# Attention Q/K L2 norms: the inverse square root moves from the Pool engine to the Vector engine, and the per-batch schedule is reordered on four engines

A Trainium2 kernel in raw Bass, reviewed for correctness before it was run.

## The reference

~~~python
import numpy as np
import jax
import jax.numpy as jnp
def _softmax(x, axis=-1):
    return jax.nn.softmax(x, axis=axis)
def _gelu(x):
    return jax.nn.gelu(x, approximate=True)
def _silu(x):
    return jax.nn.silu(x)
def _sigmoid(x):
    return jax.nn.sigmoid(x)
def _layernorm(x, axis=-1, eps=1e-05):
    m = jnp.mean(x, axis=axis, keepdims=True)
    v = jnp.var(x, axis=axis, keepdims=True)
    return (x - m) / jnp.sqrt(v + eps)
def _scatter_add(tgt, idx, src, axis=0):
    return tgt.at[idx].add(src)
def _segment_sum(src, seg, n):
    return jax.ops.segment_sum(src, seg, n)
kernel_name = 'mk_macaron_d1_jaxref_r8_d968ab'
def setup_inputs(seed: int=0):
    np.random.seed(seed)
    _w = jnp.asarray
    def _L0_attn_setup():
        import jax, jax.numpy as jnp
        import numpy as np
        D_MODEL = 128
        N_HEADS = 4
        N_KV_HEADS = 2
        HEAD_DIM = D_MODEL // N_HEADS
        N_REP = N_HEADS // N_KV_HEADS
        EPS_RMS = 1e-06
        EPS_NORM = 1e-12
        def _rmsnorm(x, w):
            var = jnp.mean(jnp.square(x), axis=-1, keepdims=True)
            return x * jax.lax.rsqrt(var + EPS_RMS) * w
        def _l2norm(x):
            n = jnp.sqrt(jnp.sum(jnp.square(x), axis=-1, keepdims=True))
            return x / jnp.maximum(n, EPS_NORM)
        key = jax.random.key(seed)
        ks = jax.random.split(key, 8)
        B, L = (2, 512)
        s = 0.02
        return {'x': jax.random.normal(ks[0], (B, L, D_MODEL), dtype=jnp.float32), 'norm_w': jnp.ones((D_MODEL,), dtype=jnp.float32), 'Wq': jax.random.normal(ks[1], (D_MODEL, N_HEADS * HEAD_DIM), dtype=jnp.float32) * s, 'Wk': jax.random.normal(ks[2], (D_MODEL, N_KV_HEADS * HEAD_DIM), dtype=jnp.float32) * s, 'Wv': jax.random.normal(ks[3], (D_MODEL, N_KV_HEADS * HEAD_DIM), dtype=jnp.float32) * s, 'Wo': jax.random.normal(ks[4], (N_HEADS * HEAD_DIM, D_MODEL), dtype=jnp.float32) * s, 'gate': jnp.asarray(0.1, dtype=jnp.float32), 'log_temperature': jnp.asarray(np.log(10.0), dtype=jnp.float32)}
    _L0_attn_in = _L0_attn_setup()
    def _L0_ffn_setup():
        import jax, jax.numpy as jnp
        import numpy as np
        DIM = 128
        HIDDEN = 384
        SCALE = 1.0 / 127.0
        def _dequant(w_int, dtype):
            return w_int.astype(dtype) * jnp.asarray(SCALE, dtype)
        key = jax.random.key(seed)
        k_x, k_g, k_u, k_d = jax.random.split(key, 4)
        x = jax.random.normal(k_x, (4, 256, DIM), dtype=jnp.float32)
        w_gate = jax.random.randint(k_g, (HIDDEN, DIM), -127, 128, dtype=jnp.int32)
        w_up = jax.random.randint(k_u, (HIDDEN, DIM), -127, 128, dtype=jnp.int32)
        w_down = jax.random.randint(k_d, (DIM, HIDDEN), -127, 128, dtype=jnp.int32)
        return {'x': x, 'w_gate': w_gate, 'w_up': w_up, 'w_down': w_down}
    _L0_ffn_in = _L0_ffn_setup()
    _d = {'L0_attn_x': _L0_attn_in['x'], 'L0_attn_norm_w': _L0_attn_in['norm_w'], 'L0_attn_Wq': _L0_attn_in['Wq'], 'L0_attn_Wk': _L0_attn_in['Wk'], 'L0_attn_Wv': _L0_attn_in['Wv'], 'L0_attn_Wo': _L0_attn_in['Wo'], 'L0_attn_gate': _L0_attn_in['gate'], 'L0_attn_log_temperature': _L0_attn_in['log_temperature'], 'L0_ffn_w_gate': _L0_ffn_in['w_gate'], 'L0_ffn_w_up': _L0_ffn_in['w_up'], 'L0_ffn_w_down': _L0_ffn_in['w_down']}
    _x0 = _d['L0_attn_x']
    _d['L0_attn_x'] = jax.random.normal(jax.random.fold_in(jax.random.key(seed), 1), (8, 1024, 128), dtype=_x0.dtype)
    del _x0
    return _d
def reference(L0_attn_x, L0_attn_norm_w, L0_attn_Wq, L0_attn_Wk, L0_attn_Wv, L0_attn_Wo, L0_attn_gate, L0_attn_log_temperature, L0_ffn_w_gate, L0_ffn_w_up, L0_ffn_w_down):
    def _L0_attn_ref(x, norm_w, Wq, Wk, Wv, Wo, gate, log_temperature):
        import jax, jax.numpy as jnp
        import numpy as np
        D_MODEL = 128
        N_HEADS = 4
        N_KV_HEADS = 2
        HEAD_DIM = D_MODEL // N_HEADS
        N_REP = N_HEADS // N_KV_HEADS
        EPS_RMS = 1e-06
        EPS_NORM = 1e-12
        def _rmsnorm(x, w):
            var = jnp.mean(jnp.square(x), axis=-1, keepdims=True)
            return x * jax.lax.rsqrt(var + EPS_RMS) * w
        def _l2norm(x):
            n = jnp.sqrt(jnp.sum(jnp.square(x), axis=-1, keepdims=True))
            return x / jnp.maximum(n, EPS_NORM)
        B, L, D = x.shape
        h = _rmsnorm(x, norm_w)
        q = (h @ Wq).reshape(B, L, N_HEADS, HEAD_DIM).transpose(0, 2, 1, 3)
        k = (h @ Wk).reshape(B, L, N_KV_HEADS, HEAD_DIM).transpose(0, 2, 1, 3)
        v = (h @ Wv).reshape(B, L, N_KV_HEADS, HEAD_DIM).transpose(0, 2, 1, 3)
        if N_REP > 1:
            k = jnp.repeat(k, N_REP, axis=1)
            v = jnp.repeat(v, N_REP, axis=1)
        q = _l2norm(q)
        k = _l2norm(k)
        scale = jnp.exp(log_temperature)
        attn = jnp.einsum('bhqd,bhkd->bhqk', q, k) * scale
        causal = jnp.tril(jnp.ones((L, L), dtype=bool))
        attn = jnp.where(causal, attn, -jnp.inf)
        attn = jax.nn.softmax(attn, axis=-1)
        out = jnp.einsum('bhqk,bhkd->bhqd', attn, v).transpose(0, 2, 1, 3).reshape(B, L, D)
        out = out @ Wo
        return x + gate * out
    def _L0_ffn_ref(x, w_gate, w_up, w_down):
        import jax, jax.numpy as jnp
        import numpy as np
        DIM = 128
        HIDDEN = 384
        SCALE = 1.0 / 127.0
        def _dequant(w_int, dtype):
            return w_int.astype(dtype) * jnp.asarray(SCALE, dtype)
        wg = _dequant(w_gate, x.dtype)
        wu = _dequant(w_up, x.dtype)
        wd = _dequant(w_down, x.dtype)
        gate = jnp.einsum('bsd,hd->bsh', x, wg)
        up = jnp.einsum('bsd,hd->bsh', x, wu)
        h = jax.nn.silu(gate) * up
        return jnp.einsum('bsh,dh->bsd', h, wd)
    x = L0_attn_x
    x = x + 0.5 * _L0_ffn_ref(_layernorm(x, axis=-1), L0_ffn_w_gate, L0_ffn_w_up, L0_ffn_w_down)
    x = x + _L0_attn_ref(_layernorm(x, axis=-1), L0_attn_norm_w, L0_attn_Wq, L0_attn_Wk, L0_attn_Wv, L0_attn_Wo, L0_attn_gate, L0_attn_log_temperature)
    x = x + 0.5 * _L0_ffn_ref(_layernorm(x, axis=-1), L0_ffn_w_gate, L0_ffn_w_up, L0_ffn_w_down)
    return x
_drawn_inputs = setup_inputs
def setup_inputs(seed=0):
    import zlib
    import numpy as np
    out = dict(_drawn_inputs(seed))
    spreads = {'L0_attn_norm_w': (1.0, 0.6)}
    factors = {'L0_attn_Wq': 64.0, 'L0_attn_Wk': 64.0, 'L0_attn_Wv': 64.0, 'L0_attn_Wo': 64.0}
    for name, (base, spread) in spreads.items():
        noise = np.random.default_rng([zlib.crc32(name.encode()), seed]).standard_normal(out[name].shape)
        drawn = base * np.exp(spread * noise) if base else spread * noise
        out[name] = jnp.asarray(drawn.astype(out[name].dtype))
    for name, factor in factors.items():
        out[name] = (out[name] * factor).astype(out[name].dtype)
    return out
~~~

## The kernel before

This version passed the check below.

Parts that the change does not touch are left out, as marked.

~~~python
import concourse.bass as bass
from concourse import mybir
from contextlib import ExitStack
dt = mybir.dt
ALU = mybir.AluOpType
ACT = mybir.ActivationFunctionType
AXX = mybir.AxisListType.X
def macaron_kernel(nc, x, norm_w, wq, wk, wv, wo, gate, log_temp, w_gate, w_up, w_down, out):
    f32, f16, bf16, i32 = dt.float32, dt.float16, dt.bfloat16, dt.int32
    P = 128
    B, L, D = x.shape
    HID = w_gate.shape[0]
    NJ = HID // P
    DQ, DK = wq.shape[1], wk.shape[1]
    HD = 32
    NH, NKV = DQ // HD, DK // HD
    NQK = NH + NKV
    TPC = 4
    CH = TPC * P
    NT = B * L // P
    NC = NT // TPC
    TPB = L // P
    QCS = L // CH
    LN_EPS, RMS_EPS, L2_MIN = 1e-5, 1e-6, 1e-12
    QSCALE = 64.0
    HOT = 32.0
    MASKED = -3e38
# ... lines 28 to 30 left out
    with ctx:
        def sb(name, shape, d=f32):
            return ctx.enter_context(nc.sbuf_tensor(name, shape, d))
        def sem(name):
            return ctx.enter_context(nc.semaphore(name))
        X = sb("X", [P, NT, D])
        ident16 = sb("ident16", [P, P], f16)
        ident32 = sb("ident32", [P, P])
        causal = sb("causal", [P, P], bf16)
        ones32 = sb("ones32", [P, HD])
        eps_ln = sb("eps_ln", [P, TPC])
        eps_rms = sb("eps_rms", [P, TPC])
        one = sb("one", [P, TPC])
        minus = sb("minus", [P, TPC])
        nhalf = sb("nhalf", [P, TPC * NQK])
        w_int = sb("w_int", [P, 3 * NJ, P], i32)
        w_flt = sb("w_flt", [P, 3 * NJ, P])
        w_nat = sb("w_nat", [P, 2, 3 * NJ, P], f16)
        WT = sb("WT", [P, 2, 3 * NJ, P], f16)
        qkvo = sb("qkvo", [P, DQ + 2 * DK + D])
        QKVO = sb("QKVO", [P, 2, DQ + 2 * DK + D], f16)
        NQKV = DQ + 2 * DK
        normw = sb("normw", [P, 1])
        colmax = sb("colmax", [P, 4])
        m4 = sb("m4", [4, 4])
        pw = sb("pw", [P, 4])
        ipw = sb("ipw", [P, 4])
        lomax = sb("lomax", [P, 1])
        lo1 = sb("lo1", [1, 1])
        loflag = sb("loflag", [1, 1], i32)
        hotflag = sb("hotflag", [1, 1], i32)
        k_silu = sb("k_silu", [P, 1])
        k_isilu = sb("k_isilu", [P, 1])
# ... lines 64 to 70 left out
        MV = [sb(f"MV{i}", [P, TPC, 2]) for i in range(2)]
        RS = [sb(f"RS{i}", [P, TPC]) for i in range(2)]
        NM = [sb(f"NM{i}", [P, TPC]) for i in range(2)]
        NB = [sb(f"NB{i}", [P, TPC]) for i in range(2)]
        XN = [sb(f"XN{i}", [P, TPC, P]) for i in range(2)]
        XT = [sb(f"XT{i}", [P, 2, CH], f16) for i in range(2)]
        NW = 1
        WD = sb("WD", [P, NW, P])
        SG = sb("SG", [P, NJ, CH])
        H = [sb(f"H{i}", [P, NJ, CH]) for i in range(2)]
        HH = [sb(f"HH{i}", [P, NJ - NW, CH], f16) for i in range(2)]
        HL = [sb(f"HL{i}", [P, NJ - NW, CH], f16) for i in range(2)]
        AMV = [sb(f"AMV{i}", [P, TPC, 2]) for i in range(2)]
        AN = [sb(f"AN{i}", [P, TPC, P]) for i in range(2)]
        AS = [sb(f"AS{i}", [P, 2, TPC, P], f16) for i in range(2)]
        rv = [sb(f"rv{i}", [P, TPC]) for i in range(2)]
        RMS = [sb(f"RMS{i}", [P, TPC]) for i in range(2)]
        A1 = [sb(f"A1{i}", [P, TPC]) for i in range(2)]
        B1 = [sb(f"B1{i}", [P, TPC]) for i in range(2)]
        SQ = sb("SQ", [P, TPC, NQK * HD])
        SS = [sb(f"SS{i}", [P, TPC, NQK]) for i in range(2)]
        R = [sb(f"R{i}", [P, TPC, NQK]) for i in range(2)]
        QN = [sb(f"QN{i}", [P, TPC, NQK, HD]) for i in range(2)]
        ST = [sb(f"ST{i}", [P, NQK, TPC, 4, HD], f16) for i in range(2)]
        QKT = [sb(f"QKT{i}", [P, QCS, NQK, CH], f16) for i in range(2)]
        V = [sb(f"V{i}", [P, TPB, NQKV]) for i in range(2)]
        PT = [sb(f"PT{i}", [P, NH, CH]) for i in range(2)]
        PVS = sb("PVS", [P, 2, CH])
        RD = sb("RD", [P, CH])
        MX = sb("MX", [P, 2, TPC, NH])
        MN = sb("MN", [P, TPC, NH])
        bridge = sb("bridge", [P, 1])
        ON = sb("ON", [P, CH])
        OH = sb("OH", [P, CH], f16)
        OL = sb("OL", [P, CH], f16)
        ps = ctx.enter_context(nc.psum_tensor("ps", [P, 8, CH], f32))
        bank = [ps[:, 2 * i:2 * i + 2, :] for i in range(4)]
        G, U = ps[:, 0:NJ, :], ps[:, NJ:2 * NJ, :]
        XP = bank[3][:, 0, :]
        DN = bank[3][:, 1, :].rearrange("p (t d) -> p t d", t=TPC)
        SCORES = bank[0:2]
        PVD = bank[2][:, :, :]
        MB = [bank[3][:, i, :] for i in range(2)]
        w_bank = [bank[2][:, 0, :], bank[2][:, 1, :], bank[0][:, 1, :]]
        s_xin = [sem(f"s_xin{i}") for i in range(2)]
        (s_w, s_wo_in, s_one, s_wready, s_wprep, s_wt, s_wpe, s_kact, s_const) = [sem("s_" + n) for n in (
            "w", "wo_in", "one", "wready", "wprep", "wt", "wpe", "kact", "const")]
        (s_stat, s_rstd, s_xn, s_xp, s_xh, s_xl, s_gate, s_up, s_silu, s_h, s_hh, s_hl, s_dn,
         s_res, s_out, s_wd) = [sem("s_" + n) for n in (
            "stat", "rstd", "xn", "xp", "xh", "xl", "gate", "up", "silu", "h", "hh", "hl", "dn",
            "res", "out", "wd")]
        (a_stat, a_rstd, a_coef, a_xn, a_y, a_xh, a_xl, a_sq, a_ss, a_r, a_qn, a_hi, a_h2, a_lo, a_full,
         a_free, a_cp, a_s, a_exp, a_pv, a_pvc, a_rd, a_on, a_oh, a_ol, a_mx) = [sem("a_" + n) for n in (
            "stat", "rstd", "coef", "xn", "y", "xh", "xl", "sq", "ss", "r", "qn", "hi", "h2", "lo",
            "full", "free", "cp", "s", "exp", "pv", "pvc", "rd", "on", "oh", "ol", "mx")]
        d_x, d_t, d_u = [[sem(f"{n}{i}") for i in range(2)] for n in ("d_x", "d_t", "d_u")]
        block = ctx.enter_context(nc.Block())
        def drive(eng, step, n, head, tail):
            for i in range(head):
                step(i, i)
            with eng.Fori(0, (n - head - tail) // 2) as it:
                for u in range(2):
                    step(head + u, it * 2 + (head + u))
            for i in range(n - tail, n):
                step(i, i)
        def pipeline(eng, ops, early=(), after={}):
            lo, hi = min(o for o, _ in ops), max(o for o, _ in ops)
            first = 2 - lo
            first += (NC - hi - first) % 2
            def step(k, c):
                for off, op in ops:
                    if 0 <= k + off < NC and (op, k + off) not in early:
                        op(k + off, c + off)
            for i in range(-hi, first):
                step(i, i)
            with eng.Fori(0, (NC - hi - first) // 2) as it:
                for u in range(2):
                    step(first + u, it * 2 + (first + u))
            for i in range(NC - hi, NC - lo):
                step(i, i)
                if i in after:
                    after[i]()
        def tiles(c):
            return X[:, bass.ds(c * TPC, TPC), :] if not isinstance(c, int) else \
                X[:, c * TPC:(c + 1) * TPC, :]
        def tile(c, t):
            if isinstance(c, int):
                return X[:, c * TPC + t, :]
            return X[:, bass.ds(c * TPC + t, 1), :].rearrange("p t d -> p (t d)")
        def ffn_dve(e, ph, when, after={}):
            def stats(k, c):
                if ph == 0:
                    e.wait_ge(s_xin[k % 2], (c - k % 2) * 8 + 16)
# ... lines 164 to 182 left out
            def hidden(k, c):
# ... lines 184 to 188 left out
                e.scalar_tensor_tensor(H[k % 2][:, :, :], SG[:, :, :], k_isilu[:, 0:1], U,
                                       ALU.mult, ALU.mult).then_inc(s_h, 1)
            def residual(k, c):
                e.wait_ge(s_dn, c + NC * ph + 1)
                e.scalar_tensor_tensor(tiles(c), DN, k_ffn[:, 0:1], tiles(c),
                                       ALU.mult, ALU.add).then_inc(s_res, 1)
            stages = (stats, sums_there, aggregate)
            early = [[(op, 0) for op in stages], [(op, 1) for op in stages]]
# ... lines 197 to 206 left out
        def ffn_pool(e, ph, when, after={}):
            def rstd(k, c):
                g = c + NC * ph
                e.wait_ge(s_stat, 2 * g + 2)
# ... lines 211 to 232 left out
        def ffn_act(e, ph, when, after={}):
            def normalise(k, c):
                g = c + NC * ph
                e.wait_ge(s_rstd, 4 * g + 4)
# ... lines 237 to 241 left out
                i.then_inc(s_xn, 1)
            def x_hi(k, c):
                g = c + NC * ph
                e.wait_ge(s_xp, g + 1)
# ... lines 246 to 263 left out
        def ffn_pe(e, ph, low, when=1):
# ... lines 265 to 290 left out
            def down(k, c):
                g = c + NC * ph
                e.wait_ge(s_hl, g + 1)
                if k >= 1 or ph:
                    e.wait_ge(s_res, g)
                if ph == 0 and k == 0:
                    e.wait_ge(s_wd, 1)
                passes = [(hp, wp, j) for hp, wp in [(0, 0), (1, 0)] + [(0, 1)] * low
                          for j in range(NW, NJ)]
                for a, (hp, wp, j) in enumerate(passes):
                    for t in range(TPC):
                        e.matmul(DN[:, t, :],
                                 (HH, HL)[hp][k % 2][:, j - NW, t * P:(t + 1) * P],
                                 WT[:, wp, 2 * NJ + j, :], start=a == 0 and t == 0,
                                 stop=False, skip_group_check=True)
                for j in range(NW):
                    for t in range(TPC):
                        i = e.matmul(DN[:, t, :], H[k % 2][:, j, t * P:(t + 1) * P], WD[:, j, :],
                                     start=False, stop=j == NW - 1, skip_group_check=True)
                i.then_inc(s_dn, 1)
            early = [(x_t, 0)]
            if when == 0:
                x_t(0, 0)
                return
            pipeline(e, [(1, gate_), (-1, down), (1, up), (3, x_t)], early)
        groups = [(qc, i) for qc in range(QCS) for i in range(TPC * (qc + 1))]
        NG = len(groups)
        G0 = TPC
        USES = {1: [("qkv", 0, 0), ("qkv", 0, 1)], 2: [("qkv", 1, 0), ("qkv", 1, 1)],
                3: [("wo", 1)], 8: [("rows", 0), ("wo", 0)], 11: [("rows", 1)]}
        MOVED = {1: [], 2: [], 3: USES[1], 4: USES[2]}
        FIRST = [("qkv", h, c) for h in range(2) for c in range(2)] + [("rows", 0)]
        LATE = [("rows", 1)]
        def row_uses(half):
            return [("m", half, h, t, kb) for h in range(NH) for t in range(TPC)
                    for kb in range(half + 1)]
        def bank_uses(shift):
            def planned(us):
                return [v for u in us
                        for v in ([u] if u[0] != "rows" else row_uses(u[1]) if shift else [])]
            def uses_in(k, g):
                us = MOVED.get(g, USES.get(g, [])) if k == 0 else USES.get(g, [])
                return planned([u for u in us if not (u[0] != "wo" and k == B - 1)
                                and not (u == ("wo", 1) and k == 0)])
            seq = [(None, u) for u in planned(FIRST) + planned(LATE)] + \
                  [(k, u) for k in range(B) for g in range(NG) for u in uses_in(k, g)] + \
                  [(B, ("wo", 1))]
            reads = {a_cp: 0, a_free: 0}
            USE = {}
            for n, (k, u) in enumerate(seq):
                s = a_cp if u[0] == "qkv" else a_free
                reads[s] += 1
                USE[k, u] = (n, s, reads[s])
            in_batch = [u for g in range(NG) for u in uses_in(1, g)]
            PER = {a_cp: sum(u[0] == "qkv" for u in in_batch),
                   a_free: sum(u[0] != "qkv" for u in in_batch), a_full: len(in_batch)}
            def at_batch(s, k, b, v):
                return v if k is None or isinstance(b, int) else v + (b - k) * PER[s]
            def await_full(e, k, b, u):
                n = USE[k, u][0]
                e.wait_ge(a_full, at_batch(a_full, k, b, n + 1))
                return MB[n % 2]
            def await_read(e, k, b, u):
# ... lines 354 to 359 left out
        def att_pe(e, shift):
            uses_in, _, await_read, seq, USE = bank_uses(shift)
            def scores(k, b, g, hp):
                qc, i = groups[g]
                n = width(g)
                G = b * NG + g
                if k * NG + g >= 1:
                    e.wait_ge(a_exp, 2 * G + hp - 1)
                if hp == 0 and i == 0:
                    e.wait_ge((d_u if shift else d_t)[qc], b * 16 + 16)
                diag = i >= TPC * qc
                for h in range(2):
                    o = SCORES[hp][:, h, 0:n]
                    i_ = e.matmul(o, QKT[k % 2][:, i // TPC, NH + hp, i % TPC * P:(i % TPC + 1) * P],
                                  QKT[k % 2][:, qc, 2 * hp + h, CH - n:CH], start=True, stop=True)
                if diag:
                    for h in range(2):
# ... lines 377 to 379 left out
            def weigh(k, b, g):
                qc, i = groups[g]
                n = width(g)
                G = b * NG + g
# ... lines 384 to 399 left out
            def use(k, b, u):
# ... lines 401 to 429 left out
                else:
                    e.wait_ge(a_ol, rb * 2 + u[1] + 1)
                    for t in range(TPC):
                        for a, (o_, wp) in enumerate([(OH, 0), (OL, 0), (OH, 1)]):
                            i_ = e.matmul(MB[q][:, t * P:(t + 1) * P], o_[:, t * P:(t + 1) * P],
                                          QKVO[:, wp, NQKV:], start=a == 0, stop=a == 2)
                i_.then_inc(a_full, 1)
            first = [u for k, u in seq if k is None and u[:2] != ("m", 1)]
            late = [u for k, u in seq if k is None and u not in first]
# ... lines 439 to 459 left out
        def att_act(e, shift, first=None):
            _, await_full, await_read, _, _ = bank_uses(shift)
            def exps(k, b, g):
                n = width(g)
                G = b * NG + g
                for hp in range(2):
                    e.wait_ge(a_s, 2 * G + hp + 1)
                    if hp == 0 and k * NG + g >= 2:
                        e.wait_ge(a_pv, G - 1)
                    e.activation(PT[g % 2][:, 2 * hp:2 * hp + 2, 0:n], SCORES[hp][:, :, 0:n], ACT.Exp,
                                 scale=k_exp[:, 0:1]).then_inc(a_exp, 1)
            def x_hi(m, half):
                e.wait_ge(a_xn, m + 1)
                if m is not half:
                    e.wait_ge(d_x[half], (m - half) * 8)
                e.activation(AS[half][:, 0, :, :], AN[half][:, :, :], ACT.Copy).then_inc(a_xh, 1)
            def qkv_out(kk, m, k, b, half):
                for c in range(2):
                    src = await_full(e, k, b, ("qkv", half, c))
                    t0 = half * TPC + 2 * c
                    e.activation(V[kk % 2][:, t0:t0 + 2, :], src.rearrange("p (t n) -> p t n", t=2),
                                 ACT.Copy).then_inc(a_cp, 1)
                await_read(e, k, b, ("qkv", half, 1))
                t0 = half * TPC
                if not (isinstance(m, int) and m < 1):
                    e.wait_ge(a_ss, 2 * m - 1)
                e.activation(SQ[:, :, :], V[kk % 2][:, t0:t0 + TPC, 0:DQ + DK], ACT.Square)\
                    .then_inc(a_sq, 1)
            def stack_hi(m, half):
                e.wait_ge(a_qn, m + 1)
                if not (isinstance(m, int) and m < 2):
                    e.wait_ge((d_u if shift else d_t)[half], (m - half) * 8)
                e.activation(ST[half][:, :, :, 0, :].rearrange("p h t d -> p t h d"),
                             QN[half][:, :, :, :], ACT.Copy).then_inc(a_hi, 1)
            def o_hi(m):
                e.wait_ge(a_on, m + 1)
                e.activation(OH[:, :], ON[:, :], ACT.Copy).then_inc(a_oh, 1)
            def pv_out(m, G, first=False):
                e.wait_ge(a_pv, G)
                if not first:
                    e.wait_ge(a_on, m)
                for i in range(2):
                    e.activation(PVS[:, i, :], PVD[:, i, :], ACT.Copy).then_inc(a_pvc, 1)
            if first is not None:
                x_hi(first[1], first[1])
                return
            for half in range(2):
                qkv_out(0, half, None, None, half)
            stack_hi(0, 0)
            exps(0, 0, 0)
            stack_hi(1, 1)
            def step(k, b):
                m0 = 2 * (b + 1)
                for g in range(NG):
                    if g == 0 and k >= 1:
                        pv_out(b * 2 - 1, b * NG)
                    if g == G0:
                        pv_out(b * 2, b * NG + G0, k == 0)
                    if g + 1 < NG:
                        exps(k, b, g + 1)
                    elif k + 1 < B:
                        exps(k + 1, b + 1, 0)
                    if g == 2 and k >= 1:
                        o_hi(b * 2 - 1)
                    if g == 6:
                        o_hi(b * 2)
                    if k + 1 < B:
                        if k == 0 and g == 1:
                            for half in range(2):
                                x_hi(2 + half, half)
                        g_ = g - 2 if k == 0 else g
                        if g_ in (1, 2):
                            qkv_out(k + 1, m0 + (g_ == 2), k, b, int(g_ == 2))
                        if g in (5, 7):
                            stack_hi(m0 + (g == 7), int(g == 7))
                    if k + 2 < B and g in (9, 10):
                        x_hi(m0 + 2 + (g == 10), int(g == 10))
            drive(e, step, B, 1, 3)
            pv_out(B * 2 - 1, B * NG)
            ffn_act(e, 1, 0)
            o_hi(B * 2 - 1)
        def att_pool(e, first=None):
            def rstds(m, half):
                e.wait_ge(a_stat, 2 * m + 2)
                if not (isinstance(m, int) and m < 2):
                    e.wait_ge(a_y, m - 1)
                e.tensor_tensor(rv[half][:, :], AMV[half][:, :, 1], eps_ln[:, :], ALU.add).then_inc(a_coef, 1)
                e.wait_ge(a_coef, 5 * m + 1)
                e.tensor_tensor(RMS[half][:, :], rv[half][:, :], eps_rms[:, :], ALU.mult).then_inc(a_coef, 1)
                e.wait_ge(a_coef, 5 * m + 2)
                e.tensor_tensor(RMS[half][:, :], RMS[half][:, :], AMV[half][:, :, 1], ALU.add)
                e.tensor_tensor(rv[half][:, :], rv[half][:, :], nhalf[:, 0:TPC], ALU.pow).then_inc(a_coef, 1)
                e.wait_ge(a_coef, 5 * m + 3)
                e.tensor_tensor(RMS[half][:, :], RMS[half][:, :], nhalf[:, 0:TPC], ALU.pow).then_inc(a_rstd, 1)
                e.tensor_tensor(A1[half][:, :], rv[half][:, :], one[:, :], ALU.add).then_inc(a_coef, 1)
                e.tensor_tensor(B1[half][:, :], rv[half][:, :], AMV[half][:, :, 0], ALU.mult).then_inc(a_coef, 1)
            def x_lo(m, half):
                e.wait_ge(a_xh, m + 1)
                e.tensor_tensor(AS[half][:, 1, :, :], AN[half][:, :, :], AS[half][:, 0, :, :],
                                ALU.subtract).then_inc(a_xl, 1)
            def norms(m, half):
                e.wait_ge(a_ss, 2 * m + 2)
                if not (isinstance(m, int) and m < 2):
                    e.wait_ge(a_qn, m - 1)
                e.tensor_tensor(R[half][:, :, :], SS[half][:, :, :],
                                nhalf[:, :].rearrange("p (t h) -> p t h", t=TPC), ALU.pow)\
                    .then_inc(a_r, 1)
            def stack_lo(m, half):
                e.wait_ge(a_hi, m + 1)
                qn = QN[half].rearrange("p t h d -> p h t d")
                e.tensor_tensor(ST[half][:, 0:NH, :, 2, :], qn[:, 0:NH, :, :],
                                ST[half][:, 0:NH, :, 0, :], ALU.subtract)
                e.tensor_tensor(ST[half][:, NH:NQK, :, 1, :], qn[:, NH:NQK, :, :],
                                ST[half][:, NH:NQK, :, 0, :], ALU.subtract).then_inc(a_lo, 1)
            def o_lo(m):
                e.wait_ge(a_oh, m + 1)
                e.tensor_tensor(OL[:, :], ON[:, :], OH[:, :], ALU.subtract).then_inc(a_ol, 1)
            if first is not None:
                {"rstds": rstds, "x_lo": x_lo}[first[0]](first[1], first[1])
                return
            norms(0, 0)
            stack_lo(0, 0)
            norms(1, 1)
            rstds(2, 0)
            stack_lo(1, 1)
            rstds(3, 1)
            x_lo(2, 0)
            x_lo(3, 1)
            def step(k, b):
                m0 = 2 * (b + 1)
                nxt = k + 1 < B
                if k >= 1:
                    o_lo(b * 2 - 1)
                if nxt:
                    norms(m0, 0)
                    norms(m0 + 1, 1)
                    stack_lo(m0, 0)
                o_lo(b * 2)
                if k + 2 < B:
                    rstds(m0 + 2, 0)
                if nxt:
                    stack_lo(m0 + 1, 1)
                if k + 2 < B:
                    rstds(m0 + 3, 1)
                    x_lo(m0 + 2, 0)
                    x_lo(m0 + 3, 1)
            drive(e, step, B, 1, 3)
            ffn_pool(e, 1, 0)
            o_lo(B * 2 - 1)
        def att_dve(e, shift, first=None):
            _, await_full, await_read, _, _ = bank_uses(shift)
            def stats(m, c, half):
                if not (isinstance(m, int) and m < 2):
                    e.wait_ge(a_coef, 5 * m - 5)
                if not (isinstance(m, int) and m < 1):
                    e.wait_ge(a_stat, 2 * m)
                for t in range(TPC):
                    i = e.bn_stats(bns[:, t, :], tile(c, t))
                i.then_inc(a_stat, 1)
                e.wait_ge(a_stat, 2 * m + 1)
                e.memset(bridge[:, :], 0.0)
                for t in range(TPC):
                    i = e.bn_aggr(AMV[half][:, t, :], bns[:, t, :])
                i.then_inc(a_stat, 1)
            def normalise(m, c, half):
                e.wait_ge(a_rstd, m + 1)
                if not (isinstance(m, int) and m < 2):
                    e.wait_ge(a_xl, m - 1)
                for t in range(TPC):
                    i = e.tensor_scalar(AN[half][:, t, :], tile(c, t), AMV[half][:, t, 0:1],
                                        RMS[half][:, t:t + 1], ALU.subtract, ALU.mult)
                i.then_inc(a_xn, 1)
            def add_norm(m, c, half):
                e.wait_ge(a_coef, 5 * m + 5)
                e.wait_ge(a_xn, m + 1)
                for t in range(TPC):
                    i = e.tensor_scalar(tile(c, t), tile(c, t), A1[half][:, t:t + 1], B1[half][:, t:t + 1],
                                        ALU.mult, ALU.subtract)
                i.then_inc(a_y, 1)
            def sums(m, half):
                e.wait_ge(a_sq, m + 1)
                if not (isinstance(m, int) and m < 2):
                    e.wait_ge(a_r, m - 1)
                e.tensor_reduce(SS[half][:, :, :], SQ[:, :, :].rearrange("p t (h d) -> p t h d", d=HD),
                                AXX, ALU.add).then_inc(a_ss, 1)
                e.wait_ge(a_ss, 2 * m + 1)
                e.tensor_scalar(SS[half][:, :, :], SS[half][:, :, :], 1.0 / (QSCALE * QSCALE), k_lim[:, 0:1],
                                ALU.mult, ALU.max).then_inc(a_ss, 1)
            def unit(kk, m, half):
                e.wait_ge(a_r, m + 1)
                if not (isinstance(m, int) and m < 2):
                    e.wait_ge(a_lo, m - 1)
                t0 = half * TPC
                e.tensor_tensor(
                    QN[half][:, :, :, :],
                    V[kk % 2][:, t0:t0 + TPC, 0:DQ + DK].rearrange("p t (h d) -> p t h d", d=HD),
                    R[half][:, :, :].unsqueeze(3).to_broadcast([P, TPC, NQK, HD]), ALU.mult)\
                    .then_inc(a_qn, 1)
            def stack_hi2(m, half):
                e.wait_ge(a_hi, m + 1)
                if shift:
                    e.memset(ST[half][:, 0:NH, :, 3, 0:2], 0.0)
                e.tensor_copy(ST[half][:, 0:NH, :, 1, :], ST[half][:, 0:NH, :, 0, :])
                e.tensor_copy(ST[half][:, NH:NQK, :, 2, :], ST[half][:, NH:NQK, :, 0, :]).then_inc(a_h2, 1)
            def rows(m, k, b, half):
                if not shift:
                    return
                for _, h, t, kb in [u[1:] for u in row_uses(half)]:
                    src = await_full(e, k, b, ("m", half, h, t, kb))
                    e.tensor_reduce(MX[:, kb, t, h:h + 1], src[:, 0:CH if kb < half else (t + 1) * P],
                                    AXX, ALU.max).then_inc(a_free, 1)
                await_read(e, k, b, ("m", half, NH - 1, TPC - 1, half))
# ... lines 672 to 674 left out
                st = [ST[half][:, 0:NH, :, 3, i].rearrange("p h t -> p t h") for i in range(2)]
                e.tensor_scalar(st[0], MN[:, :, :], -1.0, None, ALU.mult).then_inc(a_mx, 1)
                e.wait_ge(a_mx, 3 * m + 2)
                e.scalar_tensor_tensor(st[1], MN[:, :, :], -1.0, st[0], ALU.mult, ALU.subtract)\
                    .then_inc(a_mx, 1)
            def o_norm(m, first=False):
                e.wait_ge(a_pvc, 2 * m + 2)
                if not first:
                    e.wait_ge(a_ol, m)
                e.reciprocal(RD[:, :], PVS[:, 1, :]).then_inc(a_rd, 1)
                e.wait_ge(a_rd, m + 1)
                e.tensor_tensor(ON[:, :], PVS[:, 0, :], RD[:, :], ALU.mult).then_inc(a_on, 1)
            def wo_out(k, b, u, c):
                src = await_full(e, k, b, u).rearrange("p (t d) -> p t d", t=TPC)
                e.scalar_tensor_tensor(tiles(c), src, k_wo[:, 0:1], tiles(c), ALU.mult, ALU.add)\
                    .then_inc(a_free, 1)
            if first is not None:
                {"stats": stats, "normalise": normalise, "add_norm": add_norm}[first[0]](
                    first[1], first[1], first[1])
                return
            sums(0, 0)
            sums(1, 1)
            stats(2, 2, 0)
            stats(3, 3, 1)
            for half in range(2):
                unit(0, half, half)
                stack_hi2(half, half)
                rows(half, None, None, half)
            for half in range(2):
                normalise(2 + half, 2 + half, half)
            for half in range(2):
                add_norm(2 + half, 2 + half, half)
            def step(k, b):
                m0 = (b + 1) * 2
                nxt = k + 1 < B
                if k >= 1:
                    o_norm(b * 2 - 1)
                if nxt:
                    sums(m0, 0)
                    sums(m0 + 1, 1)
                if k >= 1:
                    wo_out(k, b, ("wo", 1), b * 2 - 1)
                if nxt:
                    unit(k + 1, m0, 0)
                o_norm(b * 2, k == 0)
                if nxt:
                    stack_hi2(m0, 0)
                    if k + 2 < B:
                        stats(m0 + 2, m0 + 2, 0)
                    unit(k + 1, m0 + 1, 1)
                    if k + 2 < B:
                        stats(m0 + 3, m0 + 3, 1)
                    stack_hi2(m0 + 1, 1)
                    rows(m0, k, b, 0)
                    if k + 2 < B:
                        normalise(m0 + 2, m0 + 2, 0)
                if not nxt:
                    ffn_dve(e, 1, 0)
                wo_out(k, b, ("wo", 0), b * 2)
                if k + 2 < B:
                    normalise(m0 + 3, m0 + 3, 1)
                if nxt:
                    rows(m0 + 1, k, b, 1)
                if k + 2 < B:
                    add_norm(m0 + 2, m0 + 2, 0)
                    add_norm(m0 + 3, m0 + 3, 1)
            drive(e, step, B, 1, 3)
            o_norm(B * 2 - 1)
            wo_out(B, B, ("wo", 1), B * 2 - 1)
        def by_heat(e, att):
            hot = e.value_load(hotflag[0:1, 0:1], min_val=0, max_val=1)
            with e.If(hot > 0):
                att(e, True)
            with e.Else():
                att(e, False)
        def turn(e, shift):
            def x(m):
                e.wait_ge(a_xl, m + 1)
                if m >= 2:
                    e.wait_ge(a_cp, 2 * m - 2)
                e.dma_start(XT[m % 2].rearrange("p s (t n) -> p (s t) n", n=P),
                            AS[m % 2].rearrange("p s t n -> p (s t) n"), transpose=True)\
                    .then_inc(d_x[m % 2], 16)
            def stack(m, heads, done):
                e.dma_start(QKT[m // QCS % 2][:, m % 2, 0:heads, :].rearrange("p h (t n) -> p (h t) n", n=P),
                            ST[m % 2][:, 0:heads, :, :, :].rearrange("p h t s d -> p (h t) (s d)"),
                            transpose=True).then_inc(done, 16)
            def qk(m):
                e.wait_ge(a_lo, m + 1)
                e.wait_ge(a_h2, m + 1)
                if m // QCS >= 2:
                    e.wait_ge(a_exp, (m // QCS - 1) * 2 * NG)
                stack(m, NQK, d_t[m % 2])
                if shift:
                    e.wait_ge(a_mx, 3 * m + 3)
# ... lines 770 to 800 left out
        def _(e):
# ... lines 802 to 822 left out
            e.tensor_tensor(WD[:, :, :], WT[:, 0, 2 * NJ:2 * NJ + NW, :], WT[:, 1, 2 * NJ:2 * NJ + NW, :],
                            ALU.add).then_inc(s_wd, 1)
            ffn_pool(e, 0, 1, {NC - 3: lambda: att_pool(e, ("rstds", 0)),
                               NC - 2: lambda: att_pool(e, ("rstds", 1)),
# ... lines 827 to 830 left out
        def _(e):
# ... lines 832 to 842 left out
            for r in range(3):
                e.wait_ge(s_wpe, 3 + r)
                lo, hi = 8 * r, min(8 * r + 8, 6 * NJ)
                src = w_bank[r].bitcast(f16).rearrange("p (j n) -> p j n", n=P)
                e.activation(w16[:, lo:hi, :], src[:, 0:hi - lo, :], ACT.Copy).then_inc(s_wt, 1)
            e.wait_ge(s_wready, 1)
            ffn_act(e, 0, 1, {NC - 1: lambda: [att_act(e, False, ("x_hi", h)) for h in range(2)]})
# ... lines 850 to 853 left out
        def _(e):
# ... lines 855 to 874 left out
            link(e.tensor_scalar(m4[:, 2:3].bitcast(i32), m4[:, 1:2].bitcast(i32), 0x7f800000, None,
                                 ALU.bitwise_and))
            e.tensor_scalar(m4[:, 3:4], m4[:, 2:3], 2.0, None, ALU.mult).then_inc(s_wprep, 1)
            ffn_dve(e, 0, 0.5)
            e.wait_ge(s_wpe, 2)
# ... lines 880 to 890 left out
            e.tensor_reduce(lomax[:, :], w_nat[:, 1, :, :].rearrange("p a b -> p (a b)"), AXX,
                            ALU.max, apply_absolute_value=True).then_inc(s_wprep, 1)
            link(e.tensor_scalar(k_silu[:, :], pw[:, 0:1], 1.0 / 127.0, None, ALU.mult))
            link(e.reciprocal(k_isilu[:, :], k_silu[:, :]))
# ... lines 895 to 922 left out
        def _(e):
            e.wait_ge(s_const, 2)
            e.wait_ge(s_wprep, 1)
            e.matmul(bank[0][0:4, 0, 0:P], colmax[:, :], ident32[:, :], is_transpose=True,
                     start=True, stop=True).then_inc(s_wpe, 1)
            e.wait_ge(s_wprep, 2)
            e.matmul(bank[1][:, 0, 0:4], m4[:, 3:4].to_broadcast([4, P]), ident32[0:4, 0:4],
                     start=True, stop=True).then_inc(s_wpe, 1)
            e.wait_ge(s_wprep, 3)
            blocks = [(s, j) for s in range(2) for j in range(3 * NJ)]
# ... lines 933 to 938 left out
            e.matmul(bank[1][0:1, 1, 0:P], lomax[:, :], ident32[:, :], is_transpose=True,
                     start=True, stop=True).then_inc(s_wpe, 1)
            ffn_pe(e, 0, 0, 0)
            e.wait_ge(s_wt, 3)
# ... lines 943 to 955 left out
_INS = ["L0_attn_x", "L0_attn_norm_w", "L0_attn_Wq", "L0_attn_Wk", "L0_attn_Wv", "L0_attn_Wo",
        "L0_attn_gate", "L0_attn_log_temperature", "L0_ffn_w_gate", "L0_ffn_w_up", "L0_ffn_w_down"]
def kernel(**inputs):
# ... lines 959 to 963 left out
    for name in _INS:
# ... lines 965 to 968 left out
        args.append(nc.dram_tensor(f"in_{name}", a.shape, mybir.dt.from_np(a.dtype),
                                   kind="ExternalInput").ap())
    shape = arrays["in_L0_attn_x"].shape
    args.append(nc.dram_tensor("result", shape, mybir.dt.float32, kind="ExternalOutput").ap())
# ... lines 973 to 976 left out
~~~

## The change

The reciprocal square root of the Q/K head norms was a Pool `pow`, once per half batch, between two Vector steps. The change computes it on the Vector engine for both halves together: a bit-level seed from an int32 view, then three Newton steps, counted on a new semaphore `a_inv`. That removes a round trip between engines from the chain that prepares the next batch. The QKV projection, the stack copies, the layer-norm statistics and the output normalisation are then moved to start that chain one score group earlier.

~~~diff
--- before.py
+++ after.py
@@ -41,9 +41,9 @@
         eps_ln = sb("eps_ln", [P, TPC])
         eps_rms = sb("eps_rms", [P, TPC])
         one = sb("one", [P, TPC])
         minus = sb("minus", [P, TPC])
-        nhalf = sb("nhalf", [P, TPC * NQK])
+        nhalf = sb("nhalf", [P, TPC])
         w_int = sb("w_int", [P, 3 * NJ, P], i32)
         w_flt = sb("w_flt", [P, 3 * NJ, P])
         w_nat = sb("w_nat", [P, 2, 3 * NJ, P], f16)
         WT = sb("WT", [P, 2, 3 * NJ, P], f16)
@@ -87,10 +87,13 @@
         RMS = [sb(f"RMS{i}", [P, TPC]) for i in range(2)]
         A1 = [sb(f"A1{i}", [P, TPC]) for i in range(2)]
         B1 = [sb(f"B1{i}", [P, TPC]) for i in range(2)]
         SQ = sb("SQ", [P, TPC, NQK * HD])
-        SS = [sb(f"SS{i}", [P, TPC, NQK]) for i in range(2)]
-        R = [sb(f"R{i}", [P, TPC, NQK]) for i in range(2)]
+        SS2 = sb("SS", [P, 2, TPC, NQK])
+        R2 = sb("R", [P, 2, TPC, NQK])
+        RT = sb("RT", [P, 2, TPC, NQK])
+        SS = [SS2[:, i, :, :] for i in range(2)]
+        R = [R2[:, i, :, :] for i in range(2)]
         QN = [sb(f"QN{i}", [P, TPC, NQK, HD]) for i in range(2)]
         ST = [sb(f"ST{i}", [P, NQK, TPC, 4, HD], f16) for i in range(2)]
         QKT = [sb(f"QKT{i}", [P, QCS, NQK, CH], f16) for i in range(2)]
         V = [sb(f"V{i}", [P, TPB, NQKV]) for i in range(2)]
@@ -118,11 +121,11 @@
         (s_stat, s_rstd, s_xn, s_xp, s_xh, s_xl, s_gate, s_up, s_silu, s_h, s_hh, s_hl, s_dn,
          s_res, s_out, s_wd) = [sem("s_" + n) for n in (
             "stat", "rstd", "xn", "xp", "xh", "xl", "gate", "up", "silu", "h", "hh", "hl", "dn",
             "res", "out", "wd")]
-        (a_stat, a_rstd, a_coef, a_xn, a_y, a_xh, a_xl, a_sq, a_ss, a_r, a_qn, a_hi, a_h2, a_lo, a_full,
+        (a_stat, a_rstd, a_coef, a_xn, a_y, a_xh, a_xl, a_sq, a_ss, a_inv, a_qn, a_hi, a_h2, a_lo, a_full,
          a_free, a_cp, a_s, a_exp, a_pv, a_pvc, a_rd, a_on, a_oh, a_ol, a_mx) = [sem("a_" + n) for n in (
-            "stat", "rstd", "coef", "xn", "y", "xh", "xl", "sq", "ss", "r", "qn", "hi", "h2", "lo",
+            "stat", "rstd", "coef", "xn", "y", "xh", "xl", "sq", "ss", "inv", "qn", "hi", "h2", "lo",
             "full", "free", "cp", "s", "exp", "pv", "pvc", "rd", "on", "oh", "ol", "mx")]
         d_x, d_t, d_u = [[sem(f"{n}{i}") for i in range(2)] for n in ("d_x", "d_t", "d_u")]
         block = ctx.enter_context(nc.Block())
         def drive(eng, step, n, head, tail):
@@ -315,11 +318,11 @@
             pipeline(e, [(1, gate_), (-1, down), (1, up), (3, x_t)], early)
         groups = [(qc, i) for qc in range(QCS) for i in range(TPC * (qc + 1))]
         NG = len(groups)
         G0 = TPC
-        USES = {1: [("qkv", 0, 0), ("qkv", 0, 1)], 2: [("qkv", 1, 0), ("qkv", 1, 1)],
+        USES = {0: [("qkv", 0, 0), ("qkv", 0, 1)], 1: [("qkv", 1, 0), ("qkv", 1, 1)],
                 3: [("wo", 1)], 8: [("rows", 0), ("wo", 0)], 11: [("rows", 1)]}
-        MOVED = {1: [], 2: [], 3: USES[1], 4: USES[2]}
+        MOVED = {0: [], 1: [], 3: USES[0], 4: USES[1]}
         FIRST = [("qkv", h, c) for h in range(2) for c in range(2)] + [("rows", 0)]
         LATE = [("rows", 1)]
         def row_uses(half):
             return [("m", half, h, t, kb) for h in range(NH) for t in range(TPC)
@@ -505,10 +508,10 @@
                 return
             for half in range(2):
                 qkv_out(0, half, None, None, half)
             stack_hi(0, 0)
+            stack_hi(1, 1)
             exps(0, 0, 0)
-            stack_hi(1, 1)
             def step(k, b):
                 m0 = 2 * (b + 1)
                 for g in range(NG):
                     if g == 0 and k >= 1:
@@ -520,21 +523,21 @@
                     elif k + 1 < B:
                         exps(k + 1, b + 1, 0)
                     if g == 2 and k >= 1:
                         o_hi(b * 2 - 1)
-                    if g == 6:
+                    if g == 7:
                         o_hi(b * 2)
                     if k + 1 < B:
                         if k == 0 and g == 1:
                             for half in range(2):
                                 x_hi(2 + half, half)
-                        g_ = g - 2 if k == 0 else g
-                        if g_ in (1, 2):
-                            qkv_out(k + 1, m0 + (g_ == 2), k, b, int(g_ == 2))
-                        if g in (5, 7):
-                            stack_hi(m0 + (g == 7), int(g == 7))
-                    if k + 2 < B and g in (9, 10):
-                        x_hi(m0 + 2 + (g == 10), int(g == 10))
+                        g_ = g - 3 if k == 0 else g
+                        if g_ in (0, 1):
+                            qkv_out(k + 1, m0 + g_, k, b, g_)
+                        if g in (5, 6):
+                            stack_hi(m0 + (g == 6), int(g == 6))
+                    if k + 2 < B and g in (8, 9):
+                        x_hi(m0 + 2 + (g == 9), int(g == 9))
             drive(e, step, B, 1, 3)
             pv_out(B * 2 - 1, B * NG)
             ffn_act(e, 1, 0)
             o_hi(B * 2 - 1)
@@ -556,15 +559,8 @@
             def x_lo(m, half):
                 e.wait_ge(a_xh, m + 1)
                 e.tensor_tensor(AS[half][:, 1, :, :], AN[half][:, :, :], AS[half][:, 0, :, :],
                                 ALU.subtract).then_inc(a_xl, 1)
-            def norms(m, half):
-                e.wait_ge(a_ss, 2 * m + 2)
-                if not (isinstance(m, int) and m < 2):
-                    e.wait_ge(a_qn, m - 1)
-                e.tensor_tensor(R[half][:, :, :], SS[half][:, :, :],
-                                nhalf[:, :].rearrange("p (t h) -> p t h", t=TPC), ALU.pow)\
-                    .then_inc(a_r, 1)
             def stack_lo(m, half):
                 e.wait_ge(a_hi, m + 1)
                 qn = QN[half].rearrange("p t h d -> p h t d")
                 e.tensor_tensor(ST[half][:, 0:NH, :, 2, :], qn[:, 0:NH, :, :],
@@ -576,32 +572,29 @@
                 e.tensor_tensor(OL[:, :], ON[:, :], OH[:, :], ALU.subtract).then_inc(a_ol, 1)
             if first is not None:
                 {"rstds": rstds, "x_lo": x_lo}[first[0]](first[1], first[1])
                 return
-            norms(0, 0)
             stack_lo(0, 0)
-            norms(1, 1)
+            stack_lo(1, 1)
             rstds(2, 0)
-            stack_lo(1, 1)
             rstds(3, 1)
             x_lo(2, 0)
             x_lo(3, 1)
             def step(k, b):
                 m0 = 2 * (b + 1)
                 nxt = k + 1 < B
+                later = k + 2 < B
+                if later:
+                    rstds(m0 + 2, 0)
                 if k >= 1:
                     o_lo(b * 2 - 1)
+                if later:
+                    rstds(m0 + 3, 1)
                 if nxt:
-                    norms(m0, 0)
-                    norms(m0 + 1, 1)
                     stack_lo(m0, 0)
+                    stack_lo(m0 + 1, 1)
                 o_lo(b * 2)
-                if k + 2 < B:
-                    rstds(m0 + 2, 0)
-                if nxt:
-                    stack_lo(m0 + 1, 1)
-                if k + 2 < B:
-                    rstds(m0 + 3, 1)
+                if later:
                     x_lo(m0 + 2, 0)
                     x_lo(m0 + 3, 1)
             drive(e, step, B, 1, 3)
             ffn_pool(e, 1, 0)
@@ -637,17 +630,30 @@
                                         ALU.mult, ALU.subtract)
                 i.then_inc(a_y, 1)
             def sums(m, half):
                 e.wait_ge(a_sq, m + 1)
-                if not (isinstance(m, int) and m < 2):
-                    e.wait_ge(a_r, m - 1)
                 e.tensor_reduce(SS[half][:, :, :], SQ[:, :, :].rearrange("p t (h d) -> p t h d", d=HD),
                                 AXX, ALU.add).then_inc(a_ss, 1)
                 e.wait_ge(a_ss, 2 * m + 1)
                 e.tensor_scalar(SS[half][:, :, :], SS[half][:, :, :], 1.0 / (QSCALE * QSCALE), k_lim[:, 0:1],
                                 ALU.mult, ALU.max).then_inc(a_ss, 1)
-            def unit(kk, m, half):
-                e.wait_ge(a_r, m + 1)
+            def norms(b):
+                n = 10 * b
+                e.wait_ge(a_ss, 4 * b + 4)
+                e.tensor_scalar(R2[:, :, :, :].bitcast(i32), SS2[:, :, :, :].bitcast(i32), -0.5,
+                                float(0x5f3759df), ALU.mult, ALU.add).then_inc(a_inv, 1)
+                for r in range(3):
+                    e.wait_ge(a_inv, n + 3 * r + 1)
+                    e.scalar_tensor_tensor(RT[:, :, :, :], R2[:, :, :, :], -0.5, SS2[:, :, :, :],
+                                           ALU.mult, ALU.mult).then_inc(a_inv, 1)
+                    e.wait_ge(a_inv, n + 3 * r + 2)
+                    e.tensor_tensor(RT[:, :, :, :], RT[:, :, :, :], R2[:, :, :, :], ALU.mult)\
+                        .then_inc(a_inv, 1)
+                    e.wait_ge(a_inv, n + 3 * r + 3)
+                    e.scalar_tensor_tensor(R2[:, :, :, :], RT[:, :, :, :], 1.5, R2[:, :, :, :],
+                                           ALU.add, ALU.mult).then_inc(a_inv, 1)
+            def unit(kk, b, m, half):
+                e.wait_ge(a_inv, 10 * b + 10)
                 if not (isinstance(m, int) and m < 2):
                     e.wait_ge(a_lo, m - 1)
                 t0 = half * TPC
                 e.tensor_tensor(
@@ -693,52 +699,59 @@
                     first[1], first[1], first[1])
                 return
             sums(0, 0)
             sums(1, 1)
+            norms(0)
+            for half in range(2):
+                unit(0, 0, half, half)
+                stack_hi2(half, half)
             stats(2, 2, 0)
             stats(3, 3, 1)
             for half in range(2):
-                unit(0, half, half)
-                stack_hi2(half, half)
                 rows(half, None, None, half)
             for half in range(2):
                 normalise(2 + half, 2 + half, half)
             for half in range(2):
                 add_norm(2 + half, 2 + half, half)
             def step(k, b):
                 m0 = (b + 1) * 2
                 nxt = k + 1 < B
+                later = k + 2 < B
+                if later:
+                    stats(m0 + 2, m0 + 2, 0)
                 if k >= 1:
                     o_norm(b * 2 - 1)
+                if later:
+                    stats(m0 + 3, m0 + 3, 1)
                 if nxt:
                     sums(m0, 0)
                     sums(m0 + 1, 1)
+                    norms(b + 1)
                 if k >= 1:
                     wo_out(k, b, ("wo", 1), b * 2 - 1)
                 if nxt:
-                    unit(k + 1, m0, 0)
-                o_norm(b * 2, k == 0)
+                    unit(k + 1, b + 1, m0, 0)
+                    unit(k + 1, b + 1, m0 + 1, 1)
+                if k == 0:
+                    o_norm(b * 2, True)
                 if nxt:
                     stack_hi2(m0, 0)
-                    if k + 2 < B:
-                        stats(m0 + 2, m0 + 2, 0)
-                    unit(k + 1, m0 + 1, 1)
-                    if k + 2 < B:
-                        stats(m0 + 3, m0 + 3, 1)
                     stack_hi2(m0 + 1, 1)
+                if k >= 1:
+                    o_norm(b * 2)
+                if later:
+                    normalise(m0 + 2, m0 + 2, 0)
+                    normalise(m0 + 3, m0 + 3, 1)
+                if nxt:
                     rows(m0, k, b, 0)
-                    if k + 2 < B:
-                        normalise(m0 + 2, m0 + 2, 0)
                 if not nxt:
                     ffn_dve(e, 1, 0)
                 wo_out(k, b, ("wo", 0), b * 2)
-                if k + 2 < B:
-                    normalise(m0 + 3, m0 + 3, 1)
+                if later:
+                    add_norm(m0 + 2, m0 + 2, 0)
+                    add_norm(m0 + 3, m0 + 3, 1)
                 if nxt:
                     rows(m0 + 1, k, b, 1)
-                if k + 2 < B:
-                    add_norm(m0 + 2, m0 + 2, 0)
-                    add_norm(m0 + 3, m0 + 3, 1)
             drive(e, step, B, 1, 3)
             o_norm(B * 2 - 1)
             wo_out(B, B, ("wo", 1), B * 2 - 1)
         def by_heat(e, att):
~~~

## The check

The check is the build for the chip, then a run in the instruction-level simulator with its race detector on. The run must end, and the outputs must be finite and agree with the reference within bounds. The ways it can end:

A. it passes
B. a data race: two accesses to the same memory (SBUF, PSUM or DRAM) that nothing orders, a PSUM bank conflict among them
C. a semaphore race: a wait that different increments can meet, or an increment or clear that is not ordered with a wait and can change what the wait sees
D. deadlock or hang: instructions wait on each other for ever, whether the build finds the cycle, the simulator stops, or the run times out
E. NaN or inf turns up in an output or on the way
F. wrong values: finite, but they differ from the reference by more than the check allows
G. a read of memory that was never written or still holds another tile's data, or an access out of bounds
H. the build refuses the kernel: no space, an operand or instruction that the hardware rules do not allow, or a check of the builder such as low-precision accumulation
I. the chip stops the program with an error

## The review, before the run

**Counts on `a_inv`.** `norms(b)` increments once for the seed and three times in each of three rounds, so 10 per batch, with `n = 10 * b`. Round r waits for n+3r+1, n+3r+2 and n+3r+3, and its last increment brings n+3r+4, which the next round waits for. `unit` waits for `10 * b + 10`. `norms(0)` runs in the prologue and `norms(b + 1)` in steps 0 to 6, in step with `unit(k + 1, b + 1, ...)`. The first wait, `a_ss >= 4 * b + 4`, equals two increments for each of m = 2b and 2b+1. Only Vector increments `a_inv`.

**SS2, R2, RT on one engine.** This is where dropping `a_r` could hurt.
- The last read of SS2 brings n+8, which Vector itself waits for. The next `sums` may overwrite it.
- R2 is read by `unit` and rewritten by the next `norms`. Between them `stack_hi2` waits for `a_hi`, which ACT raises only after waiting for `a_qn` from `unit`, for both halves.
- RT's last read brings n+10, which `unit` waits for.
- All three are fully written before they are read.

**V written one group earlier.** For k >= 1, `qkv_out` at g == 0 overwrites V of batch b-1. In the same g, `pv_out(b * 2 - 1, b * NG)` has already waited for `a_pv >= b*12`, so all weighing of batch b-1 is done. `unit` sees V complete through `a_sq`.

**MB banks.** USES moves qkv from groups 1, 2 to 0, 1, still ahead of `("wo", 1)` at 3. MOVED keeps batch 0 at 3, 4, and `g_ = g - 3` makes ACT agree. The order of `seq`, hence every USE number, bank parity and PER, is unchanged. Vector still reads wo1, rows 0, wo0, rows 1 in that order.

**Deadlock, batch b, k >= 1.**
- PE's qkv at g = 0 needs the XT transposes, hence `x_lo(m0)`, `x_hi` and `normalise` of step k-1; none needs PE in batch b.
- Pool's leading `rstds(m0 + 2)` needs `stats(m0 + 2)`, now Vector's first work. That waits for `a_coef` 5(m0+1), raised by `rstds(m0)` one step earlier.
- wo1 at g = 3 needs `o_lo(2b-1)`, then `o_hi` at g = 2, then `o_norm(2b-1)`; Vector does that before it waits for wo1.
- `stack_hi` at 5 and 6, then `o_hi` at 7, match Vector (`unit` twice, `stack_hi2` twice, `o_norm(2b)`) and Pool (`stack_lo` twice, `o_lo(2b)`). wo0 at g = 8 needs only `exps(8)` before that `o_hi`. This assumes PE issues scores one group ahead, as ACT's order implies.
- `x_hi` at 8 and 9 needs both `normalise` calls, which now precede `rows` and `wo_out`.
- In step 0, `stats(5)` needs `rstds(3)` from Pool's prologue. The order holds.

**Other reuse.** OH is rewritten after `a_on`; `o_norm(2b)` follows `wo_out` of wo1 in Vector order, so PE has finished reading. AN, AMV, RMS, A1 and B1 keep their waits on `a_xl`, `a_coef`, `a_xn` and `a_y`. QN is guarded by `a_lo`, and SQ by `a_ss >= 2*m - 1`.

**Numerics.** The Vector engine page of the Trainium skill gives fp32 arithmetic with integers converted. The word of a positive float times -0.5 plus 0x5f3759df is rounded by about a hundred units of the last place, near 2^-16 relative, small beside the seed's 3.4%. The result stays positive and inside int32. Three rounds go about 1.8e-3, 5e-6, then fp32 rounding. (R·-0.5)·SS, times R, stays near -0.5, so nothing overflows even at the clamp.

**Shapes and space.** The operands in `norms` are the whole tensors R2, RT and SS2, all of shape `[P, 2, TPC, NQK]`. RT adds 192 bytes per partition and `nhalf` gives back 80; the visible buffers total about 189 KB against about 208 KiB. The visible reads of `nhalf` slice `0:TPC`.

Least trust: the int32 `tensor_scalar` with float immediates in `norms`, followed by PE's unseen step order around g = 0 and g = 8.

A 86%, B 4%, C 1%, D 3%, E 1%, F 2%, G 1%, H 2%, I 0%.

Forecast: A.

## The result

The version passed the check.

## An earlier try

An earlier version of this change deadlocked:

~~~text
DeadlockException: Deadlock detected!
simulate(): machine quiescent with 47 timeline(s) still parked — deadlock:
  core 0 I-10459: parked on DeviceAcquire { device: Engine { engine: PE, component: WAIT_STAGE }, role: OTHER, parts: DeviceParts { mask: 65535, mode: 0 } }
  core 0 I-10459: parked on SemWait { wait: SyncWait { sync_type: semaphore, id: 155, ant_name: Some("d_t0"), wait_mode: sem_ge_imm, wait_value: Some(16), wait_reg: None }, receive_overhead_ns: 29 }
  core 0 I-10460: parked on DeviceAcquire { device: Engine { engine: PE, component: WAIT_STAGE }, role: OTHER, parts: DeviceParts { mask: 65535, mode: 0 } }
  core 0 I-10461: parked on DeviceAcquire { device: Engine { engine: PE, component: WAIT_STAGE }, role: OTHER, parts: DeviceParts { mask: 65535, mode: 0 } }
  core 0 I-10462: parked on DeviceAcquire { device: Engine { engine: PE, component: WAIT_STAGE }, role: OTHER, parts: DeviceParts { mask: 65535, mode: 0 } }
  core 0 I-10463: parked on DeviceAcquire { device: Engine { engine: PE, component: WAIT_STAGE }, role: OTHER, parts: DeviceParts { mask: 65535, mode: 0 } }
[cut]
~~~

From that version to this one:

~~~diff
--- before.py
+++ after.py
@@ -503,34 +503,34 @@
                     e.wait_ge(a_on, m)
                 for i in range(2):
                     e.activation(PVS[:, i, :], PVD[:, i, :], ACT.Copy).then_inc(a_pvc, 1)
             if first is not None:
                 x_hi(first[1], first[1])
                 return
             for half in range(2):
                 qkv_out(0, half, None, None, half)
             stack_hi(0, 0)
+            stack_hi(1, 1)
             exps(0, 0, 0)
-            stack_hi(1, 1)
             def step(k, b):
                 m0 = 2 * (b + 1)
                 for g in range(NG):
                     if g == 0 and k >= 1:
                         pv_out(b * 2 - 1, b * NG)
                     if g == G0:
                         pv_out(b * 2, b * NG + G0, k == 0)
                     if g + 1 < NG:
                         exps(k, b, g + 1)
                     elif k + 1 < B:
                         exps(k + 1, b + 1, 0)
                     if g == 2 and k >= 1:
                         o_hi(b * 2 - 1)
-                    if g == 6:
+                    if g == 7:
                         o_hi(b * 2)
                     if k + 1 < B:
                         if k == 0 and g == 1:
                             for half in range(2):
                                 x_hi(2 + half, half)
                         g_ = g - 3 if k == 0 else g
                         if g_ in (0, 1):
                             qkv_out(k + 1, m0 + g_, k, b, g_)
                         if g in (5, 6):
@@ -567,22 +567,22 @@
                                 ST[half][:, 0:NH, :, 0, :], ALU.subtract)
                 e.tensor_tensor(ST[half][:, NH:NQK, :, 1, :], qn[:, NH:NQK, :, :],
                                 ST[half][:, NH:NQK, :, 0, :], ALU.subtract).then_inc(a_lo, 1)
             def o_lo(m):
                 e.wait_ge(a_oh, m + 1)
                 e.tensor_tensor(OL[:, :], ON[:, :], OH[:, :], ALU.subtract).then_inc(a_ol, 1)
             if first is not None:
                 {"rstds": rstds, "x_lo": x_lo}[first[0]](first[1], first[1])
                 return
+            stack_lo(0, 0)
+            stack_lo(1, 1)
             rstds(2, 0)
-            stack_lo(0, 0)
             rstds(3, 1)
-            stack_lo(1, 1)
             x_lo(2, 0)
             x_lo(3, 1)
             def step(k, b):
                 m0 = 2 * (b + 1)
                 nxt = k + 1 < B
                 later = k + 2 < B
                 if later:
                     rstds(m0 + 2, 0)
                 if k >= 1:
~~~

## Why

The riskiest part of this change is the order of blocking waits on in-order engines. The earlier try decides where that order is tight.

**Prologue.** The earlier try had the same Vector prologue as now.
- ACT ran `stack_hi(0, 0)`, then `exps(0, 0, 0)`, then `stack_hi(1, 1)`.
- Pool ran `rstds(2, 0)`, then `stack_lo(0, 0)`.
- Vector ran `unit` and `stack_hi2` for both halves, then `stats(2, 2, 0)`.

The waits closed a ring:
1. ACT's `exps` needed `a_s` 1 from PE.
2. PE's first product on transposed Q/K needed `d_t0` at 16.
3. That DMA sits behind `e.wait_ge(a_lo, m + 1)`.
4. `a_lo` comes from `stack_lo(0, 0)`, which on Pool stood behind `rstds(2, 0)`.
5. `rstds(2, 0)` waits for `a_stat` 6, while halves 0 and 1 bring it only to 4.
6. The rest comes from `stats(2, 2, 0)`, which on Vector stands behind `stack_hi2(1, 1)`.
7. `stack_hi2(1, 1)` needs `a_hi` 2, from `stack_hi(1, 1)`, which on ACT stood behind `exps`.

The log's `d_t0` wait at value 16 is the second link. The old kernel escaped this twice over: Vector ran `stats(2, 2, 0)` before `unit`, and Pool ran `stack_lo(0, 0)` before `rstds(2, 0)`. This version puts `stack_hi(1, 1)` ahead of `exps(0, 0, 0)` and both `stack_lo` calls ahead of `rstds`. By the code either move alone cuts this ring, but with `shift` the Pool move alone would leave another: `exps(0, 0, 0)` needs scores that wait for `d_u`, and the `a_mx` that stands before that DMA comes from `rows` on Vector, behind `stack_hi2(1, 1)`. Neither move was run alone.

**Batches k >= 1.** The third edit, `if g == 7:` for `o_hi(b * 2)`, cuts another ring. Within one g, `o_hi` stands before `stack_hi`. With `o_hi(b * 2)` at g = 6, it would come before `stack_hi(m0 + 1, 1)`. It waits for `a_on` from `o_norm(b * 2)`, which on Vector stands after `stack_hi2(m0 + 1, 1)`, and that waits for the very `stack_hi`. At k = 0 `o_norm(b * 2, True)` comes first, so only later batches would stop. The earlier try halted before that, so this ring is counted from code, not run.

**Norm buffers without `a_r`.** `norms` makes 1 + 3·3 = 10 increments per batch, and `unit` waits for `10 * b + 10`.
- SS2: the last read brings n+8, and Vector waits on that before any later `sums`.
- R2: `unit` reads it. Before the next seed write, Vector passes `stack_hi2` for both halves, whose `a_hi` ACT raises only after `a_qn`. A next `norms` placed before those `stack_hi2` calls would lose this chain; a second one remains, since `sums` waits for `a_sq`, and ACT's Square for the next batch stands behind both `stack_hi` calls.
- RT: every step waits for the one before it, so no read of RT in `norms` depends on program order alone.

**V and the banks.** At g = 0 ACT runs `pv_out(b * 2 - 1, b * NG)` before `qkv_out`, so all weighing of batch b-1 is done before its V buffer is rewritten. USES, MOVED and `g_ = g - 3` moved together and keep `seq` in its old order. Leaving MOVED's empty lists keyed on 1 and 2 would have placed half 0's qkv twice in batch 0 and shifted the `USE` numbers after it.

**Numerics.** The Vector engine page of the Trainium skill says integer operands are computed in fp32, exact only below 2^24. The seed therefore loses up to about a hundred units, near 1e-5 relative, far below its 3.4% error. Three Newton rounds absorb both. With one round, about 1.8e-3 would remain; whether the bounds allow that was not run.

**Not settled.** The log is cut and shows only PE lines. It does not tell whether that wait stood in `scores` or in a row-maximum product, nor which heat branch ran. PE's order within a group is in lines left out; only the pass supports it.

## On a chip

The code waits on a semaphore before each dependent Vector step of `norms`, which the Trainium skill's Vector engine page gives as one remedy on silicon, where a same-engine read-after-write can read stale data. The pass leaves open whether the chip's int32 `tensor_scalar` gives the same seed and whether timings the simulator did not produce expose another order; nothing shown tests either.

## The review in hindsight

The forecast was right. One step that bears on it was matching the engines' orders in one steady batch: "`stack_hi` at 5 and 6, then `o_hi` at 7, match Vector". The third edit made after the earlier try, `o_hi` at g = 7, depends on exactly that agreement. The `a_inv` count and the route from `unit` through `a_qn` and `a_hi` to the next write of R2 also hold.

The real flaw is the prologue. On the order of waits at startup the review gave one bullet, "In step 0, `stats(5)` needs `rstds(3)` from Pool's prologue. The order holds." It never walked ACT's `stack_hi(1, 1)` and `exps(0, 0, 0)` against Pool's `stack_lo` and `rstds(2, 0)` and Vector's `stats(2, 2, 0)`. All those lines are printed, and the earlier try deadlocked with those same calls in another order. The same review text would have passed an order in which the prologue hangs, so its 3% for D was less earned than it looks.

The assumption about PE's order within a group was stated openly and concerns lines left out.

## What to carry to other kernels

When calls are reordered on several in-order engines, write the call lists side by side for the prologue as well as for a steady trip, and follow each wait to the call that must come first on the other engine. Delaying a producer on one engine and moving its consumer forward on another, as `stats(2, 2, 0)` and `rstds(2, 0)` were in the earlier try, can close a ring through a third engine whose own order did not change. When a wait is dropped because its semaphore goes away, name the chain that now orders the next write after the last read.
